# A change to a kernel

A Trainium2 kernel in Tile for eight cores. Each change is traced through the code before it is run; then its result is given, and at the end why.

## The inputs

From the reference program:

~~~python
kernel_name = 'mk_macaron_d2_jaxref_r8_6e575e'
~~~

The reference program's inputs, by name, type and shape, before any split over the cores:

~~~text
L0_attn_x: bfloat16 [1, 2048, 128]
L0_attn_Wq: bfloat16 [256, 128]
L0_attn_Wkv_down: bfloat16 [64, 128]
L0_attn_Wk_up: bfloat16 [256, 64]
L0_attn_Wv_up: bfloat16 [256, 64]
L0_attn_Wo: bfloat16 [128, 256]
L0_ffn_Wr: bfloat16 [128, 8]
L0_ffn_br: bfloat16 [8]
L0_ffn_W1: bfloat16 [8, 128, 512]
L0_ffn_b1: bfloat16 [8, 512]
L0_ffn_W2: bfloat16 [8, 512, 256]
L0_ffn_b2: bfloat16 [8, 256]
L0_ffn_W3: bfloat16 [8, 256, 128]
L0_ffn_b3: bfloat16 [8, 128]
L1_attn_Wqkv: bfloat16 [128, 384]
L1_attn_Wo: bfloat16 [128, 128]
L1_ffn_router_w: bfloat16 [32, 128]
L1_ffn_router_bias: bfloat16 [32]
L1_ffn_gate_w: bfloat16 [32, 128, 128]
L1_ffn_up_w: bfloat16 [32, 128, 128]
L1_ffn_down_w: bfloat16 [32, 128, 128]
L1_ffn_sgate_w: bfloat16 [512, 128]
L1_ffn_sup_w: bfloat16 [512, 128]
L1_ffn_sdown_w: bfloat16 [128, 512]
~~~

## The kernel

This version passes the check below.

~~~python
import numpy as np
import concourse.bass as bass
from concourse import mybir
BF = mybir.dt.bfloat16
F32 = mybir.dt.float32
FH = mybir.dt.float16
U32 = mybir.dt.uint32
ACT = mybir.ActivationFunctionType
ALU = mybir.AluOpType
AX = mybir.AxisListType
EV = (1, 3, 5, 7)
GROUPS = [list(range(8))]
SHIFT0 = 40.0
SC0 = 32 ** -0.5
SC1 = 8 ** -0.5
def input_shard_spec():
    m = ("core_a", "core_b", "hbm")
    return {
        "L0_attn_x": (None, m, None),
        "L1_ffn_gate_w": (m, None, None),
        "L1_ffn_up_w": (m, None, None),
        "L1_ffn_down_w": (m, None, None),
    }
def _consts():
    c = np.zeros((128, 152), np.float32)
    c[:, :128] = np.eye(128)
    c[np.arange(128), 128 + np.arange(128) // 8] = 1.0
    c[:, 144:152] = np.arange(8)
    return c
def _rope():
    inv = 1.0 / 10000.0 ** (np.arange(0, 8, 2, dtype=np.float32) / 8)
    fr = np.outer(np.arange(2048, dtype=np.float32), inv).astype(np.float32)
    emb = np.concatenate([fr, fr], -1)
    cos, sin = np.cos(emb), np.sin(emb)
    out = np.zeros((8, 128, 2, 2, 128), np.float32)
    for r in range(8):
        for a in range(2):
            tok = r * 256 + 2 * np.arange(128) + a
            for p in range(128):
                out[r, p, a, 0] = cos[tok, p % 8]
                out[r, p, a, 1] = sin[tok, p % 8]
    return out.reshape(8 * 128, 512)
class K:
    def __init__(self, tc, ins, outs, pools):
        self.tc, self.nc, self.ins, self.out = tc, tc.nc, ins, outs[0]
        self.wp, self.sp, self.pt, self.pp, self.dp = pools
    def sc(self):
        return self.pp.tile([128, 512], F32, tag="sc", name="sc", bufs=3)
    def acc(self):
        return self.pp.tile([128, 512], F32, tag="acc", name="acc", bufs=2)
    def good(self, l, slot, n):
        pass
    def misc(self, shape=(128, 512), dt=F32):
        return self.pp.tile(list(shape), dt, tag="misc", name="misc", bufs=3)
    def scm(self, shape=(128, 512), dt=F32):
        return self.pp.tile(list(shape), dt, tag="sc", name="scm", bufs=3)
    def const(self, shape, dt, name):
        return self.wp.tile(shape, dt, name=name, tag=name)
    def after(self, inst, anchor):
        self.tc.add_manual_dep(inst.ins, anchor.ins.name,
                               mybir.DependencyInfo(mybir.DependencyClass.NoSync, mybir.DependencyReason.DATA), reason="issue order")
        return inst
    def load(self):
        nc, ins = self.nc, self.ins
        pid = nc.gpsimd.partition_id()
        self.x = self.const([128, 2, 128], F32, "x")
        xb = self.const([128, 2, 128], BF, "xb")
        nc.sync.dma_start(out=xb[:], in_=ins["L0_attn_x"][0].rearrange("(p a) d -> p a d", a=2))
        cst = self.const([128, 152], F32, "cst")
        nc.scalar.dma_start(out=cst[:], in_=nc.inline_tensor(_consts(), name="cst_tab")[:, :])
        self.cst = cst
        self.idf = cst[:, 0:128]
        self.iota8 = cst[:, 144:152]
        self.bp = self.const([128, 896], BF, "bp")
        nc.vector.memset(self.bp[:], 0.0)
        self.mpad = [self.const([128, 128], FH, f"mpad{a}") for a in range(2)]
        for a in range(2):
            nc.vector.memset(self.mpad[a][:], 0.0)
        self.mhalf = self.const([128, 1], F32, "mhalf")
        nc.gpsimd.memset(self.mhalf[:], -0.5)
        self.wr = self.const([128, 8], BF, "wr")
        nc.sync.dma_start(out=self.wr[:], in_=ins["L0_ffn_Wr"][:, :])
        self.br = self.const([128, 8], BF, "br")
        nc.sync.dma_start(out=self.br[:], in_=ins["L0_ffn_br"][:].partition_broadcast(128))
        nc.scalar.dma_start(out=self.bp[0:8, 0:512], in_=ins["L0_ffn_b1"][:, :])
        nc.scalar.dma_start(out=self.bp[0:8, 512:768], in_=ins["L0_ffn_b2"][:, :])
        nc.scalar.dma_start(out=self.bp[0:8, 768:896], in_=ins["L0_ffn_b3"][:, :])
        self.w1 = self.const([128, 8, 512], BF, "w1")
        self.w2 = self.const([128, 8, 4, 256], BF, "w2")
        self.w3 = self.const([128, 8, 2, 128], BF, "w3")
        w1 = ins["L0_ffn_W1"].rearrange("e d f -> d e f")
        w2 = ins["L0_ffn_W2"].rearrange("e (p c) g -> p e c g", c=4)
        w3 = ins["L0_ffn_W3"].rearrange("e (p c) d -> p e c d", c=2)
        for i in range(2):
            nc.sync.dma_start(out=self.w1[:, 4 * i:4 * i + 4], in_=w1[:, 4 * i:4 * i + 4])
        def ld(q, shape, src, name):
            t = self.const(shape, BF, name)
            q.dma_start(out=t[:], in_=src)
            return t
        self.kvd = ld(nc.scalar, [64, 128], ins["L0_attn_Wkv_down"][:, :], "kvd")
        self.wq = ld(nc.scalar, [32, 8, 128], ins["L0_attn_Wq"].rearrange("(h i) d -> i h d", i=32), "wq")
        self.wku = ld(nc.scalar, [32, 8, 64], ins["L0_attn_Wk_up"].rearrange("(h i) d -> i h d", i=32), "wku")
        for i in range(4):
            nc.sync.dma_start(out=self.w2[:, 2 * i:2 * i + 2], in_=w2[:, 2 * i:2 * i + 2])
        nc.sync.dma_start(out=self.w3[:], in_=w3)
        self.raw = {}
        self.raw["g"] = ld(nc.sync, [128, 4, 128], ins["L1_ffn_gate_w"].rearrange("e h d -> h e d"), "rawg")
        self.raw["u"] = ld(nc.sync, [128, 4, 128], ins["L1_ffn_up_w"].rearrange("e h d -> h e d"), "rawu")
        self.raw["d"] = ld(nc.sync, [128, 4, 128], ins["L1_ffn_down_w"].rearrange("e d h -> d e h"), "rawd")
        self.wvu = ld(nc.sync, [32, 8, 64], ins["L0_attn_Wv_up"].rearrange("(h i) d -> i h d", i=32), "wvu")
        self.wo0 = ld(nc.sync, [128, 256], ins["L0_attn_Wo"][:, :], "wo0")
        self.rw = ld(nc.sync, [32, 128], ins["L1_ffn_router_w"][:, :], "rw")
        self.rb = ld(nc.sync, [128, 32], ins["L1_ffn_router_bias"][:].partition_broadcast(128), "rb")
        self.sraw = {}
        self.sraw["g"] = ld(nc.sync, [128, 4, 128], ins["L1_ffn_sgate_w"].rearrange("(s h) d -> h s d", s=4), "srawg")
        self.sraw["u"] = ld(nc.sync, [128, 4, 128], ins["L1_ffn_sup_w"].rearrange("(s h) d -> h s d", s=4), "srawu")
        self.sraw["d"] = ld(nc.sync, [128, 4, 128], ins["L1_ffn_sdown_w"].rearrange("d (s h) -> d s h", s=4), "srawd")
        self.wqkv = ld(nc.sync, [128, 384], ins["L1_attn_Wqkv"][:, :], "wqkv")
        self.wo1 = ld(nc.sync, [128, 128], ins["L1_attn_Wo"][:, :], "wo1")
        self.rope = self.const([128, 2, 2, 128], F32, "rope")
        self.pid = pid
        nc.vector.tensor_copy(self.x[:], xb[:])
        self.idb = self.const([128, 128], BF, "idb")
        nc.vector.tensor_copy(self.idb[:], self.idf)
        self.idh = self.const([128, 128], FH, "idh")
        nc.vector.tensor_copy(self.idh[:], self.idf)
        self.wr32 = self.const([128, 8], F32, "wr32")
        nc.vector.tensor_copy(self.wr32[:], self.wr[:])
        self.mine0 = [self.const([128, 194], FH, f"mine0{a}") for a in range(2)]
        self.mine1 = [self.const([128, 272], FH, f"mine1{a}") for a in range(2)]
        self.qp = [self.const([128, 8, 128], FH, f"qp{a}") for a in range(2)]
        self.lat = [self.const([128, 8, 194], FH, f"lat{a}") for a in range(2)]
        self.kv1 = [self.const([128, 8, 272], FH, f"kv1{a}") for a in range(2)]
        self.mineo = [self.const([128, 128], BF, f"mineo{a}") for a in range(2)]
        self.ev = self.const([128, 8, 2, 128], BF, "ev")
    def init1(self):
        nc = self.nc
        for a in range(2):
            for i in (nc.gpsimd.memset(self.mine0[a][64:128, 0:128], 1.0),
                      nc.gpsimd.memset(self.mine0[a][:, 192:194], 1.0),
                      nc.gpsimd.memset(self.qp[a][64:128], -SHIFT0 / 64)):
                self.after(i, self.lastpow)
    def init2(self):
        nc = self.nc
        tab = nc.inline_tensor(_rope(), name="rope_tab")
        p = self.lastpow
        self.after(nc.gpsimd.dma_start(out=self.rope[:].rearrange("p a b c -> p (a b c)"), in_=tab[bass.ds(self.pid * 128, 128), :]), p)
        for a in range(2):
            self.after(nc.gpsimd.memset(self.mine1[a][:, 128:272], 1.0), p)
        self.m16 = self.const([128, 16, 128], FH, "m16")
        self.after(nc.gpsimd.tensor_copy(self.m16[:], self.cst[:, 128:144].unsqueeze(2).to_broadcast([128, 16, 128])), p)
    def prep0(self):
        nc = self.nc
        self.kvdT = self.const([128, 64], BF, "kvdT")
        ps = self.misc((128, 1024), BF)
        nc.tensor.transpose(ps[:, 0:64], self.kvd[:], self.idb[0:64, 0:64])
        nc.vector.tensor_copy(self.kvdT[:], ps[:, 0:64])
        self.A2 = self.const([128, 8, 64], FH, "A2")
        pa = self.misc()
        for h in range(8):
            nc.tensor.matmul(pa[:, 64 * h:64 * h + 64], lhsT=self.wq[:, h, :], rhs=self.wku[:, h, :], start=True, stop=True)
        nc.vector.tensor_scalar_mul(self.A2[:], pa[:].rearrange("p (h c) -> p h c", h=8), SC0)
    def prep1(self):
        nc = self.nc
        po = self.misc((128, 1024), BF)
        for h in range(8):
            self.after(nc.tensor.transpose(po[0:32, 128 * h:128 * h + 128], self.wo0[:, 32 * h:32 * h + 32], self.idb[:]), self.anchor)
        woT = self.const([32, 8, 128], BF, "woT")
        nc.vector.tensor_copy(woT[:], po[0:32, :].rearrange("p (h d) -> p h d", h=8))
        self.B = self.const([128, 4, 128], FH, "B")
        for j in range(2):
            pb = self.misc()
            for c in range(4):
                h = 2 * c + j
                nc.tensor.matmul(pb[64 * j:64 * j + 64, 128 * c:128 * c + 128], lhsT=self.wvu[:, h, :], rhs=woT[:, h, :], start=True, stop=True)
            nc.vector.tensor_copy(self.B[64 * j:64 * j + 64].rearrange("p c d -> p (c d)"), pb[64 * j:64 * j + 64, :])
        self.wrot = self.const([128, 2, 16, 2, 4], BF, "wrot")
        wv = self.wqkv[:, 0:256].rearrange("p (s h b c) -> p (s h) b c", s=2, h=16, b=2)
        ro = self.wrot[:].rearrange("p s h b c -> p (s h) b c")
        self.after(nc.vector.tensor_scalar_mul(ro[:, :, 0, :], wv[:, :, 1, :], -1.0), self.anchord)
        self.after(nc.vector.tensor_copy(ro[:, :, 1, :], wv[:, :, 0, :]), self.anchord)
    def prep2(self):
        nc = self.nc
        ps = self.misc((128, 32), BF)
        self.after(nc.tensor.transpose(ps[:], self.rw[:], self.idb[0:32, 0:32]), self.anchor)
        self.rwT = self.const([128, 32], F32, "rwT")
        nc.vector.tensor_copy(self.rwT[:], ps[:])
        self.wT, self.wS = {}, {}
        own = {}
        for nm in ("g", "u", "d"):
            ps = self.misc((128, 4, 128), BF)
            for i in range(4):
                self.after(nc.tensor.transpose(ps[:, i, :], self.raw[nm][:, i, :], self.idb[:]), self.anchor)
            own[nm] = self.const([128, 4, 128], BF, "own" + nm)
            nc.vector.tensor_copy(own[nm][:], ps[:])
            yield 0.8
        for nm in ("g", "u", "d"):
            self.wT[nm] = self.const([128, 32, 128], BF, "wT" + nm)
            self.exchange(self.wT[nm][:].rearrange("p (r e) t -> p r (e t)", r=8), own[nm][:].rearrange("p e t -> p (e t)"))
            yield 2
        for nm in ("g", "u", "d"):
            ps = self.misc((128, 4, 128), BF)
            for i in range(4):
                self.after(nc.tensor.transpose(ps[:, i, :], self.sraw[nm][:, i, :], self.idb[:]), self.anchor)
            self.wS[nm] = self.const([128, 4, 128], BF, "wS" + nm)
            nc.vector.tensor_copy(self.wS[nm][:], ps[:])
            yield 0.8
    def W(self, nm, k):
        return self.wT[nm][:, k, :] if k < 32 else self.wS[nm][:, k - 32, :]
    def ln(self, a, dt):
        nc = self.nc
        x = self.x[:, a, :]
        st = self.sp.tile([128, 6], F32, tag="st", name="st")
        mv = self.sp.tile([128, 2], F32, tag="mv", name="mv")
        nc.vector.bn_stats(st[:], x)
        nc.vector.bn_aggr(mv[:], st[:])
        ve = self.sp.tile([128, 1], F32, tag="ve", name="ve")
        nc.vector.tensor_scalar_add(ve[:], mv[:, 1:2], 1e-5)
        rs = self.sp.tile([128, 1], F32, tag="rs", name="rs")
        self.lastpow = nc.gpsimd.tensor_tensor(rs[:], ve[:], self.mhalf[:], ALU.pow)
        xn = self.sp.tile([128, 128], dt, tag="xn" + ("f" if dt == F32 else "b"), name="xn")
        nc.vector.tensor_scalar(xn[:], x, mv[:, 0:1], rs[:], op0=ALU.subtract, op1=ALU.mult)
        return xn
    def ln_T(self, a, router, al):
        nc = self.nc
        xT = self.sp.tile([128, 128], FH, tag="xT", name="xT")
        if router:
            xn = self.ln(a, F32)
            ps = al((128, 128))
            nc.tensor.transpose(ps[:], xn[:], self.idf)
            x32 = self.sp.tile([128, 128], F32, tag="x32", name="x32")
            nc.vector.tensor_copy(x32[:], ps[:])
            nc.vector.tensor_copy(xT[:], x32[:])
            return xT, x32
        xn = self.ln(a, FH)
        ps = al((128, 128), FH)
        nc.tensor.transpose(ps[:], xn[:], self.idh[:])
        nc.vector.tensor_copy(xT[:], ps[:])
        return xT
    def f0(self, a, al):
        nc = self.nc
        xT, x32 = self.ln_T(a, True, al)
        yield 3
        pl = al((128, 8))
        nc.tensor.matmul(pl[:], lhsT=x32[:], rhs=self.wr32[:], start=True, stop=True)
        lg = self.sp.tile([128, 8], F32, tag="lg", name="lg")
        nc.vector.tensor_add(lg[:], pl[:], self.br[:])
        m8 = self.sp.tile([128, 8], F32, tag="m8", name="m8")
        nc.vector.max(m8[:], lg[:])
        i8 = self.sp.tile([128, 8], U32, tag="i8", name="i8")
        nc.vector.max_index(i8[:], m8[:], lg[:])
        f8 = self.sp.tile([128, 1], F32, tag="f8", name="f8")
        nc.vector.tensor_copy(f8[:], i8[:, 0:1])
        mp = self.mpad[a]
        nc.vector.tensor_scalar(mp[:, 0:8], self.iota8, f8[:], None, op0=ALU.is_equal)
        yield 1.5
        pt = al((128, 128), FH)
        nc.tensor.transpose(pt[:], mp[:], self.idh[:])
        mT = self.sp.tile([128, 128], FH, tag="mT", name="mT")
        nc.vector.tensor_copy(mT[:], pt[:])
        mb = self.sp.tile([128, 8, 128], FH, tag="mb", name="mb")
        for q in range(2):
            pb = al((128, 4, 128))
            for e in range(4):
                nc.tensor.matmul(pb[:, e, :], lhsT=mp[:, 4 * q + e:4 * q + e + 1].to_broadcast([128, 128]), rhs=self.idh[:], start=True, stop=True)
            nc.scalar.activation(mb[:, 4 * q:4 * q + 4], pb[:], ACT.Copy)
        xm = self.sp.tile([128, 8, 128], FH, tag="xm", name="xm")
        nc.vector.tensor_tensor(xm[:], xT[:].unsqueeze(1).to_broadcast([128, 8, 128]), mb[:], ALU.mult)
        yield 2
        p1 = al((128, 4, 128))
        w1 = self.w1[:].rearrange("p e (f c) -> p e c f", c=4)
        bp1 = self.bp[:, 0:512].rearrange("p (f c) -> p c f", c=4)
        for c in range(4):
            nc.tensor.matmul(p1[:, c, :], lhsT=bp1[:, c, :], rhs=mT[:], start=True, stop=False)
            for e in range(8):
                nc.tensor.matmul(p1[:, c, :], lhsT=w1[:, e, c, :], rhs=xm[:, e, :], start=False, stop=e == 7)
            yield 0.6
        h1 = self.sp.tile([128, 4, 128], FH, tag="h1", name="h1")
        nc.scalar.activation(h1[:], p1[:], ACT.Gelu)
        p2 = al((128, 2, 128))
        w2 = self.w2[:].rearrange("p e c (f k) -> p e c k f", k=2)
        bp2 = self.bp[:, 512:768].rearrange("p (f k) -> p k f", k=2)
        nc.tensor.matmul(p2[:, 0, :], lhsT=bp2[:, 0, :], rhs=mT[:], start=True, stop=False, skip_group_check=True)
        nc.tensor.matmul(p2[:, 1, :], lhsT=bp2[:, 1, :], rhs=mT[:], start=False, stop=False, skip_group_check=True)
        for q in range(4):
            h1m = self.sp.tile([128, 2, 4, 128], FH, tag="h1m", name="h1m", bufs=3)
            nc.vector.tensor_tensor(h1m[:], h1[:].unsqueeze(1).to_broadcast([128, 2, 4, 128]),
                                    mb[:, 2 * q:2 * q + 2].unsqueeze(2).to_broadcast([128, 2, 4, 128]), ALU.mult)
            for ee in range(2):
                e = 2 * q + ee
                for k in range(2):
                    for c in range(4):
                        nc.tensor.matmul(p2[:, k, :], lhsT=w2[:, e, c, k, :], rhs=h1m[:, ee, c, :], start=False,
                                         stop=e == 7 and c == 3, skip_group_check=True)
            yield 1.2
        h2 = self.sp.tile([128, 2, 128], FH, tag="h2", name="h2")
        nc.scalar.activation(h2[:], p2[:], ACT.Gelu)
        h2m = self.sp.tile([128, 8, 2, 128], FH, tag="h2m", name="h2m")
        nc.vector.tensor_tensor(h2m[:], h2[:].unsqueeze(1).to_broadcast([128, 8, 2, 128]),
                                mb[:].unsqueeze(2).to_broadcast([128, 8, 2, 128]), ALU.mult)
        yield 1.5
        py = al((128, 128))
        nc.tensor.matmul(py[:], lhsT=mT[:], rhs=self.bp[:, 768:896], start=True, stop=False)
        for e in range(8):
            for k in range(2):
                self.lastl3 = nc.tensor.matmul(py[:], lhsT=h2m[:, e, k, :], rhs=self.w3[:, e, k, :], start=False, stop=e == 7 and k == 1)
        self.lastres = nc.vector.scalar_tensor_tensor(self.x[:, a, :], py[:], 0.5, self.x[:, a, :], op0=ALU.mult, op1=ALU.add)
        yield 1.3
    def exchange(self, dst, src, pat="R p f -> S p R f"):
        with self.tc.collective(replica_groups=GROUPS, shared_outs=[dst], sems=1) as cc:
            (recv,) = cc.sems
            cc.remote_dma_broadcast_einops(dst, src, remote_sem=recv, repeat=pat)
            cc.wait_inc(recv, 16, acquire=[dst])
    def qkv0(self, a, al):
        nc = self.nc
        xT = self.ln_T(a, False, al)
        yield 3
        ps = al((128, 192))
        nc.tensor.matmul(ps[0:64, 0:128], lhsT=self.kvdT[:], rhs=xT[:], start=True, stop=True)
        nc.tensor.matmul(ps[:, 128:192], lhsT=xT[:], rhs=self.kvdT[:], start=True, stop=True)
        m = self.mine0[a]
        nc.vector.tensor_copy(m[0:64, 0:128], ps[0:64, 0:128])
        nc.vector.tensor_copy(m[:, 128:192], ps[:, 128:192])
        self.exchange(self.lat[a][:], m[:])
        qp = self.qp[a]
        for j in range(2):
            pq = al((64, 512))
            for i in range(4):
                nc.tensor.matmul(pq[:, 128 * i:128 * i + 128], lhsT=self.A2[:, 4 * j + i, :], rhs=xT[:], start=True, stop=True)
            nc.scalar.activation(qp[0:64, 4 * j:4 * j + 4].rearrange("p h t -> p (h t)"), pq[:], ACT.Copy)
            yield 0.7
    def attn0(self, a):
        nc = self.nc
        qp = self.qp[a]
        acc = [self.acc() for _ in range(2)]
        self.ac[a] = acc
        def score(n):
            kh, r, j = n // 16, n // 2 % 8, n % 2
            sc = self.sc()
            nc.tensor.matmul(sc[:], lhsT=self.lat[kh][:, r, 0:128],
                             rhs=qp[:, 4 * j:4 * j + 4].rearrange("p h t -> p (h t)"), start=True, stop=True)
            pT = self.pt.tile([128, 512], BF, tag="pT", name="pT")
            nc.scalar.activation(pT[:], sc[:], ACT.Exp)
            return pT
        def av(n, pT):
            kh, r, j = n // 16, n // 2 % 8, n % 2
            for i in range(4):
                nc.tensor.matmul(acc[j][:, 65 * i:65 * i + 65], lhsT=pT[:, 128 * i:128 * i + 128], rhs=self.lat[kh][:, r, 128:193],
                                 start=n < 2 and i == 0, stop=n >= 30, skip_group_check=True)
        yield from self.pipe(32, score, av)
    def pipe(self, n, score, av):
        q = []
        for k in range(n):
            q.append(score(k))
            if k >= 2:
                av(k - 2, q[k - 2])
            yield 0.5
        for k in (n - 2, n - 1):
            av(k, q[k])
    def tail0(self, a, al):
        nc = self.nc
        acc = self.ac[a]
        rl = self.sp.tile([128, 2, 4], F32, tag="rl", name="rl")
        o = self.sp.tile([128, 2, 4, 64], FH, tag="o0", name="o0")
        for j in range(2):
            av = acc[j][:, 0:260].rearrange("p (i c) -> p i c", c=65)
            self.good(av[:, :, 64], 2 * a + j, 4)
            nc.vector.reciprocal(rl[:, j], av[:, :, 64])
            nc.vector.tensor_tensor(o[:, j], av[:, :, 0:64], rl[:, j].unsqueeze(2).to_broadcast([128, 4, 64]), ALU.mult)
        of = o[:].rearrange("p j i c -> p (j i c)")
        pt = al((128, 4, 128), FH)
        for c in range(4):
            nc.tensor.transpose(pt[:, c, :], of[:, 128 * c:128 * c + 128], self.idh[:])
        oT = self.sp.tile([128, 4, 128], FH, tag="oT", name="oT")
        nc.vector.tensor_copy(oT[:], pt[:])
        py = al((128, 128))
        for c in range(4):
            nc.tensor.matmul(py[:], lhsT=oT[:, c, :], rhs=self.B[:, c, :], start=c == 0, stop=c == 3)
        nc.vector.tensor_add(self.x[:, a, :], py[:], self.x[:, a, :])
        yield 2.5
    def f1(self, a, al, last=False, silu=True):
        nc = self.nc
        xT, x32 = self.ln_T(a, True, al)
        yield 3
        pl = al((128, 32))
        nc.tensor.matmul(pl[:], lhsT=x32[:], rhs=self.rwT[:], start=True, stop=True)
        lg = self.sp.tile([128, 32], F32, tag="lg1", name="lg1")
        nc.vector.tensor_add(lg[:], pl[:], self.rb[:])
        m8 = self.sp.tile([128, 8], F32, tag="m8", name="m8")
        nc.vector.max(m8[:], lg[:])
        nm = self.sp.tile([128, 1], F32, tag="nm", name="nm")
        nc.vector.tensor_scalar_mul(nm[:], m8[:, 0:1], -1.0)
        ex = self.sp.tile([128, 32], F32, tag="ex", name="ex")
        z = self.sp.tile([128, 1], F32, tag="z", name="z")
        nc.scalar.activation(ex[:], lg[:], ACT.Exp, bias=nm[:], accum_out=z[:])
        es = self.sp.tile([128, 32], F32, tag="es", name="es")
        s = self.sp.tile([128, 1], F32, tag="s", name="s")
        nc.vector.scalar_tensor_tensor(es[:], lg[:], m8[:, 3:4], ex[:], op0=ALU.is_ge, op1=ALU.mult, accum_out=s[:])
        dn = self.sp.tile([128, 1], F32, tag="dn", name="dn")
        nc.vector.scalar_tensor_tensor(dn[:], z[:], 1e-12, s[:], op0=ALU.mult, op1=ALU.max)
        rd = self.sp.tile([128, 1], F32, tag="rd", name="rd")
        nc.vector.reciprocal(rd[:], dn[:])
        w = self.sp.tile([128, 32], FH, tag="w", name="w")
        nc.vector.tensor_scalar_mul(w[:], es[:], rd[:])
        pw = al((32, 128), FH)
        nc.tensor.transpose(pw[:], w[:], self.idh[:])
        wT = self.sp.tile([32, 128], FH, tag="wT", name="wT")
        nc.vector.tensor_copy(wT[:], pw[:])
        wd = self.dp.tile([32, 128], FH, tag="wd", name="wd")
        nc.sync.dma_start(out=wd[:], in_=wT[:])
        wb = self.wp.tile([128, 32, 128], FH, tag=f"wb{a}", name="wb")
        for i in range(2):
            nc.sync.dma_start(out=wb[:, 16 * i:16 * i + 16].rearrange("p e t -> p (e t)"),
                              in_=wd[16 * i:16 * i + 16].rearrange("e t -> (e t)").partition_broadcast(128))
        sg = self.sp.tile([128, 36, 128], FH, tag="sg", name="sg")
        def up(g):
            v = sg[:, 4 * g:4 * g + 4]
            pu = al((128, 4, 128))
            for i in range(4):
                nc.tensor.matmul(pu[:, i, :], lhsT=self.W("u", 4 * g + i), rhs=xT[:], start=True, stop=True)
            if silu and g in EV:
                us = self.sp.tile([128, 4, 128], FH, tag="us", name="us", bufs=2)
                nc.scalar.activation(us[:], pu[:], ACT.Copy)
                nc.vector.tensor_tensor(v, us[:], v, ALU.mult)
            else:
                nc.vector.tensor_tensor(v, pu[:], v, ALU.mult)
        yield 2
        for g in range(9):
            v = sg[:, 4 * g:4 * g + 4]
            pg = self.scm((128, 4, 128)) if silu else al((128, 4, 128))
            for i in range(4):
                nc.tensor.matmul(pg[:, i, :], lhsT=self.W("g", 4 * g + i), rhs=xT[:], start=True, stop=True)
            if silu:
                nc.scalar.activation(v, pg[:], ACT.Silu)
                if g:
                    up(g - 1)
            else:
                th = self.sp.tile([128, 4, 128], F32, tag="th", name="th", bufs=2)
                nc.scalar.activation(th[:], pg[:], ACT.Tanh, scale=0.5)
                nc.vector.scalar_tensor_tensor(v, th[:], 1.0, pg[:], op0=ALU.add, op1=ALU.mult)
                up(g)
                yield 1.3
        if silu:
            yield 6
            up(8)
        yield 1.5
        for g in range(8):
            v = sg[:, 4 * g:4 * g + 4]
            eng = nc.gpsimd if g in (0, 4) else nc.vector
            eng.tensor_tensor(v, wb[:, 4 * g:4 * g + 4], v, ALU.mult)
        yield 2.5
        py = al((128, 128))
        for i, k in enumerate(list(range(32, 36)) + [4 * g + i for g in (1, 2, 3, 5, 6, 7, 0, 4) for i in range(4)]):
            nc.tensor.matmul(py[:], lhsT=sg[:, k, :], rhs=self.W("d", k), start=i == 0, stop=i == 35)
        xv = self.x[:, a, :]
        ov = self.mineo[a][:] if last else xv
        nc.vector.scalar_tensor_tensor(ov, py[:], 0.5 if silu else 0.25, xv, op0=ALU.mult, op1=ALU.add)
        if last:
            self.exchange(self.ev[:, :, a, :], self.mineo[a][:])
            nc.sync.dma_start(out=self.out[0].rearrange("(r p a) d -> a p r d", r=8, a=2)[a], in_=self.ev[:, :, a, :])
        yield 2.5
    def qkv1(self, a, al):
        nc = self.nc
        xT = self.ln_T(a, False, al)
        yield 2.5
        ps = al((128, 2, 2, 128))
        for s in range(2):
            nc.tensor.matmul(ps[:, 0, s, :], lhsT=self.wqkv[:, 128 * s:128 * s + 128], rhs=xT[:], start=True, stop=True)
            nc.tensor.matmul(ps[:, 1, s, :], lhsT=self.wrot[:, s].rearrange("p h b c -> p (h b c)"), rhs=xT[:], start=True, stop=True)
        t1 = self.sp.tile([128, 2, 128], F32, tag="t1", name="t1")
        t2 = self.sp.tile([128, 2, 128], F32, tag="t2", name="t2")
        nc.vector.tensor_tensor(t1[:], ps[:, 0], self.rope[:, a, 0].unsqueeze(1).to_broadcast([128, 2, 128]), ALU.mult)
        nc.vector.tensor_tensor(t2[:], ps[:, 1], self.rope[:, a, 1].unsqueeze(1).to_broadcast([128, 2, 128]), ALU.mult)
        m = self.mine1[a]
        nc.vector.tensor_add(m[:, 0:128], t1[:, 1], t2[:, 1])
        pv = al((128, 128))
        nc.tensor.matmul(pv[:], lhsT=xT[:], rhs=self.wqkv[:, 256:384], start=True, stop=True)
        nc.vector.tensor_copy(m[:, 128:272].rearrange("p (h c) -> p h c", c=9)[:, :, 0:8], pv[:].rearrange("p (h c) -> p h c", c=8))
        self.exchange(self.kv1[a][:], m[:])
        qT = self.sp.tile([128, 128], FH, tag="qT", name="qT")
        nc.vector.tensor_add(qT[:], t1[:, 0], t2[:, 0])
        qm = self.sp.tile([128, 16, 128], FH, tag="qm", name="qm")
        for eng, i0, n in ((nc.vector, 0, 12), (nc.gpsimd, 12, 4)):
            eng.tensor_tensor(qm[:, i0:i0 + n], qT[:].unsqueeze(1).to_broadcast([128, n, 128]), self.m16[:, i0:i0 + n], ALU.mult)
        self.qm[a] = qm
        yield 2.5
    def attn1(self, a, kh):
        nc = self.nc
        kv = self.kv1[kh]
        qm = self.qm[a]
        if kh == 0:
            self.ac[a] = self.acc()
        acc = self.ac[a]
        def score(n):
            r, b = n // 4, n % 4
            sc = self.sc()
            nc.tensor.matmul(sc[:], lhsT=kv[:, r, 0:128], rhs=qm[:, 4 * b:4 * b + 4].rearrange("p h t -> p (h t)"), start=True, stop=True)
            pT = self.pt.tile([128, 512], BF, tag="pT", name="pT")
            nc.scalar.activation(pT[:], sc[:], ACT.Exp, scale=SC1)
            return pT
        def av(n, pT):
            r, b = n // 4, n % 4
            for i in range(4):
                h = 4 * b + i
                nc.tensor.matmul(acc[:, 9 * h:9 * h + 9], lhsT=pT[:, 128 * i:128 * i + 128],
                                 rhs=kv[:, r, 128 + 9 * h:128 + 9 * h + 9],
                                 start=kh == 0 and r == 0 and h == 0, stop=kh == 1 and r == 7, skip_group_check=True)
        yield from self.pipe(32, score, av)
    def tail1(self, a, al):
        nc = self.nc
        acc = self.ac[a]
        av = acc[:, 0:144].rearrange("p (h c) -> p h c", c=9)
        self.good(av[:, :, 8], 4 + a, 16)
        rl = self.sp.tile([128, 16], F32, tag="rl1", name="rl1")
        nc.vector.reciprocal(rl[:], av[:, :, 8])
        o = self.sp.tile([128, 16, 8], FH, tag="o1", name="o1")
        nc.vector.tensor_tensor(o[:], av[:, :, 0:8], rl[:].unsqueeze(2).to_broadcast([128, 16, 8]), ALU.mult)
        pt = al((128, 128), FH)
        nc.tensor.transpose(pt[:], o[:].rearrange("p h c -> p (h c)"), self.idh[:])
        oT = self.sp.tile([128, 128], FH, tag="oT1", name="oT1")
        nc.vector.tensor_copy(oT[:], pt[:])
        py = al((128, 128))
        nc.tensor.matmul(py[:], lhsT=oT[:], rhs=self.wo1[:], start=True, stop=True)
        nc.vector.tensor_add(self.x[:, a, :], py[:], self.x[:, a, :])
        yield 2.5
    def prep(self):
        self.init1()
        self.prep0()
        yield 1
    def prepb(self):
        self.init2()
        self.prep1()
        yield 2
        yield from self.prep2()
    def mark(self):
        self.anchor = self.lastl3
        self.anchord = self.lastres
        yield 0.1
    def run(self):
        self.qm, self.ac = {}, {}
        self.load()
        junk = self.const([128, 512], BF, "junk")
        nc = self.nc
        nc.vector.memset(junk[:], 0.0)
        pj = self.scm()
        for _ in range(14):
            nc.tensor.matmul(pj[:], lhsT=junk[:, 0:128], rhs=junk[:], start=True, stop=True)
        m, s = self.misc, self.scm
        T = {
            "Z": ([], lambda: []),
            "F0": ([("Z", 0)], lambda: [self.f0(0, m), self.mark(), self.qkv0(0, m)]),
            "F1": ([("Z", 8)], lambda: [self.f0(1, s), self.qkv0(1, s)]),
            "P0": ([("Z", 8)], lambda: [self.prep()]),
            "P": ([("F0", 0)], lambda: [self.prepb()]),
            "A0": ([("F0", 2), ("F1", 0)], lambda: [self.attn0(0)]),
            "A1": ([("A0", 0)], lambda: [self.attn0(1)]),
            "C0": ([("A0", 0), ("P", 0)], lambda: [self.tail0(0, m), self.f0(0, m), self.f1(0, m), self.qkv1(0, m)]),
            "C1": ([("A1", 0)], lambda: [self.tail0(1, m), self.f0(1, m), self.f1(1, m), self.qkv1(1, m)]),
            "B0": ([("C0", 3), ("A1", 0)], lambda: [self.attn1(0, 0)]),
            "B1": ([("C1", 3), ("B0", 0)], lambda: [self.attn1(0, 1)]),
            "B2": ([("B1", 0)], lambda: [self.attn1(1, 0), self.attn1(1, 1)]),
            "D0": ([("B1", 0)], lambda: [self.tail1(0, m), self.f1(0, m, True, False)]),
            "D1": ([("B2", 0)], lambda: [self.tail1(1, m), self.f1(1, m, True)]),
        }
        with self.tc.manual_schedule(engines={mybir.EngineType.Activation}):
            self.sched(T)
    def sched(self, T):
        done, live = {}, {}
        while len(done) < len(T):
            for k, (deps, mk) in T.items():
                if k not in done and k not in live and all(d in done for d, _ in deps):
                    live[k] = [max([done[d] + o for d, o in deps] + [0.0]), mk(), 0]
            k = min(live, key=lambda n: live[n][0])
            st = live[k]
            try:
                if not st[1]:
                    done[k] = st[0]
                    del live[k]
                    continue
                st[0] += next(st[1][st[2]])
            except StopIteration:
                st[2] += 1
                if st[2] == len(st[1]):
                    done[k] = st[0]
                    del live[k]
def kernel(tc, ins, outs):
    with (
        tc.tile_pool(name="wp", bufs=1) as wp,
        tc.tile_pool(name="sp", bufs=2) as sp,
        tc.tile_pool(name="pt", bufs=5) as pt,
        tc.tile_pool(name="pp", bufs=1, space=bass.MemoryType.PSUM) as pp,
        tc.tile_pool(name="dp", bufs=2, space=bass.MemoryType.DRAM) as dp,
    ):
        K(tc, ins, outs, (wp, sp, pt, pp, dp)).run()
~~~

## The check

Each version is built for the chip and then run in the instruction-level simulator with its race detector on. The run must end, and the outputs must be finite and agree with the reference within bounds. A version can fail by a data race, a semaphore race, a deadlock, NaN or inf, wrong values, a read of memory that it has not written, or a refusal by the build. The simulator fills memory that was never written with NaN and refuses most reads of bytes that still belong to an earlier tile. Tile gives a tile its slot at its first write; tiles of one tag take their slots in the order in which the code first writes them, while other ready work may be reordered; a deadlock over slots is found when the kernel is built.

## Change 1, to the kernel above

~~~diff
--- before.py
+++ after.py
@@ -13,6 +13,7 @@
 SHIFT0 = 40.0
 SC0 = 32 ** -0.5
 SC1 = 8 ** -0.5
+LMIN, LMAX = 1e-30, 1e25
 def input_shard_spec():
     m = ("core_a", "core_b", "hbm")
     return {
@@ -43,13 +44,29 @@
 class K:
     def __init__(self, tc, ins, outs, pools):
         self.tc, self.nc, self.ins, self.out = tc, tc.nc, ins, outs[0]
+        self.safe = False
         self.wp, self.sp, self.pt, self.pp, self.dp = pools
     def sc(self):
         return self.pp.tile([128, 512], F32, tag="sc", name="sc", bufs=3)
     def acc(self):
         return self.pp.tile([128, 512], F32, tag="acc", name="acc", bufs=2)
-    def good(self, l, slot, n):
-        pass
+    def good(self, rl, off, n):
+        if self.safe:
+            return
+        nc = self.nc
+        c = self.sp.tile([128, 16], F32, tag="gc", name="gc")
+        nc.gpsimd.tensor_scalar(c[:, 0:n], rl, LMIN, LMAX, op0=ALU.max, op1=ALU.min)
+        nc.gpsimd.tensor_tensor(self.flag[:, off:off + n], c[:, 0:n], rl, ALU.is_equal)
+    def verdict(self):
+        nc = self.nc
+        self.exchange(self.flags[:], self.flag[:])
+        ps = self.pp.tile([128, 512], F32, tag="acc", name="pf", bufs=2)
+        nc.tensor.matmul(ps[0:1, 0:384], lhsT=self.idone[:], rhs=self.flags[:].rearrange("p r c -> p (r c)"), start=True, stop=True)
+        n = self.sp.tile([1, 1], F32, tag="nbad", name="nbad")
+        nc.vector.tensor_reduce(n[:], ps[0:1, 0:384], AX.X, ALU.add)
+        self.bad = self.const([1, 1], mybir.dt.int32, "bad")
+        nc.vector.tensor_scalar(self.bad[:], n[:], float(384 * 128), None, op0=ALU.not_equal)
+        yield 0.1
     def misc(self, shape=(128, 512), dt=F32):
         return self.pp.tile(list(shape), dt, tag="misc", name="misc", bufs=3)
     def scm(self, shape=(128, 512), dt=F32):
@@ -131,6 +148,10 @@
         self.qp = [self.const([128, 8, 128], FH, f"qp{a}") for a in range(2)]
         self.lat = [self.const([128, 8, 194], FH, f"lat{a}") for a in range(2)]
         self.kv1 = [self.const([128, 8, 272], FH, f"kv1{a}") for a in range(2)]
+        self.flag = self.const([128, 48], FH, "flag")
+        self.flags = self.const([128, 8, 48], FH, "flags")
+        self.idone = self.const([128, 1], FH, "idone")
+        nc.gpsimd.memset(self.idone[:], 1.0)
         self.mineo = [self.const([128, 128], BF, f"mineo{a}") for a in range(2)]
         self.ev = self.const([128, 8, 2, 128], BF, "ev")
     def init1(self):
@@ -348,6 +369,62 @@
                 nc.tensor.matmul(acc[j][:, 65 * i:65 * i + 65], lhsT=pT[:, 128 * i:128 * i + 128], rhs=self.lat[kh][:, r, 128:193],
                                  start=n < 2 and i == 0, stop=n >= 30, skip_group_check=True)
         yield from self.pipe(32, score, av)
+    def safe_attn(self, nh, scale, lhs, kf, rhs4, vf, width, acc):
+        nc = self.nc
+        m = self.sp.tile([128, 16], F32, tag="sm", name="sm")
+        for h in range(nh):
+            mx = self.sp.tile([128, 4], F32, tag="smx", name="smx")
+            for g in range(4):
+                sc = self.sc()
+                nc.tensor.matmul(sc[:], lhsT=lhs(h), rhs=rhs4(g // 2, g % 2), start=True, stop=True)
+                nc.vector.tensor_reduce(mx[:, g:g + 1], sc[:], AX.X, ALU.max)
+            nc.vector.tensor_reduce(m[:, h:h + 1], mx[:], AX.X, ALU.max, negate=True)
+        for j in range(nh // 4):
+            dg = self.sp.tile([128, 4, 128], F32, tag="th", name="dg", bufs=2)
+            for i in range(4):
+                nc.vector.tensor_scalar_mul(dg[:, i, :], self.idf, m[:, 4 * j + i:4 * j + i + 1])
+            for n in range(16):
+                kh, r = n // 8, n % 8
+                sc = self.sc()
+                for i in range(4):
+                    v = sc[:, 128 * i:128 * i + 128]
+                    nc.tensor.matmul(v, lhsT=kf(kh, r), rhs=lhs(4 * j + i), start=True, stop=False)
+                    nc.tensor.matmul(v, lhsT=self.ones32[:], rhs=dg[:, i, :], start=False, stop=True)
+                pT = self.pt.tile([128, 512], BF, tag="pT", name="pT")
+                nc.scalar.activation(pT[:], sc[:], ACT.Exp, scale=scale)
+                for i in range(4):
+                    dst, first = acc(4 * j + i)
+                    nc.tensor.matmul(dst, lhsT=pT[:, 128 * i:128 * i + 128], rhs=vf(4 * j + i, kh, r),
+                                     start=n == 0 and first, stop=n == 15, skip_group_check=True)
+        yield 0.1
+    def attn0s(self, a):
+        acc = self.ac[a] = [self.acc() for _ in range(2)]
+        return self.safe_attn(
+            8, 1.0, lambda h: self.qp[a][0:64, h, :], lambda kh, r: self.lat[kh][0:64, r, 0:128],
+            lambda kh, g: self.lat[kh][0:64, 4 * g:4 * g + 4, 0:128], lambda h, kh, r: self.lat[kh][:, r, 128:193], 65,
+            lambda h: (acc[h // 4][:, 65 * (h % 4):65 * (h % 4) + 65], h % 4 == 0))
+    def attn1s(self, a):
+        acc = self.ac[a] = self.acc()
+        return self.safe_attn(
+            16, SC1, lambda h: self.qm[a][:, h, :], lambda kh, r: self.kv1[kh][:, r, 0:128],
+            lambda kh, g: self.kv1[kh][:, 4 * g:4 * g + 4, 0:128], lambda h, kh, r: self.kv1[kh][:, r, 128 + 9 * h:137 + 9 * h], 9,
+            lambda h: (acc[:, 9 * h:9 * h + 9], h == 0))
+    def run_safe(self):
+        nc = self.nc
+        self.safe = True
+        m = self.misc
+        xb = self.const([128, 2, 128], BF, "xb")
+        nc.sync.dma_start(out=xb[:], in_=self.ins["L0_attn_x"][0].rearrange("(p a) d -> p a d", a=2))
+        nc.vector.tensor_copy(self.x[:], xb[:])
+        self.ones32 = self.const([128, 128], F32, "ones32")
+        nc.vector.memset(self.ones32[:], 1.0)
+        steps = [(lambda a=a, f=f: f(a)) for f in (
+            lambda a: self.f0(a, m), lambda a: self.qkv0(a, m), self.attn0s, lambda a: self.tail0(a, m),
+            lambda a: self.f0(a, m), lambda a: self.f1(a, m), lambda a: self.qkv1(a, m), self.attn1s,
+            lambda a: self.tail1(a, m), lambda a: self.f1(a, m, True)) for a in range(2)]
+        for st in steps:
+            for _ in st():
+                pass
     def pipe(self, n, score, av):
         q = []
         for k in range(n):
@@ -364,9 +441,9 @@
         o = self.sp.tile([128, 2, 4, 64], FH, tag="o0", name="o0")
         for j in range(2):
             av = acc[j][:, 0:260].rearrange("p (i c) -> p i c", c=65)
-            self.good(av[:, :, 64], 2 * a + j, 4)
             nc.vector.reciprocal(rl[:, j], av[:, :, 64])
             nc.vector.tensor_tensor(o[:, j], av[:, :, 0:64], rl[:, j].unsqueeze(2).to_broadcast([128, 4, 64]), ALU.mult)
+        self.good(rl[:].rearrange("p j i -> p (j i)"), 8 * a, 8)
         of = o[:].rearrange("p j i c -> p (j i c)")
         pt = al((128, 4, 128), FH)
         for c in range(4):
@@ -510,11 +587,11 @@
         nc = self.nc
         acc = self.ac[a]
         av = acc[:, 0:144].rearrange("p (h c) -> p h c", c=9)
-        self.good(av[:, :, 8], 4 + a, 16)
         rl = self.sp.tile([128, 16], F32, tag="rl1", name="rl1")
         nc.vector.reciprocal(rl[:], av[:, :, 8])
         o = self.sp.tile([128, 16, 8], FH, tag="o1", name="o1")
         nc.vector.tensor_tensor(o[:], av[:, :, 0:8], rl[:].unsqueeze(2).to_broadcast([128, 16, 8]), ALU.mult)
+        self.good(rl[:], 16 + 16 * a, 16)
         pt = al((128, 128), FH)
         nc.tensor.transpose(pt[:], o[:].rearrange("p h c -> p (h c)"), self.idh[:])
         oT = self.sp.tile([128, 128], FH, tag="oT1", name="oT1")
@@ -560,10 +637,13 @@
             "B1": ([("C1", 3), ("B0", 0)], lambda: [self.attn1(0, 1)]),
             "B2": ([("B1", 0)], lambda: [self.attn1(1, 0), self.attn1(1, 1)]),
             "D0": ([("B1", 0)], lambda: [self.tail1(0, m), self.f1(0, m, True, False)]),
-            "D1": ([("B2", 0)], lambda: [self.tail1(1, m), self.f1(1, m, True)]),
+            "D1": ([("B2", 0)], lambda: [self.tail1(1, m), self.verdict(), self.f1(1, m, True)]),
         }
         with self.tc.manual_schedule(engines={mybir.EngineType.Activation}):
             self.sched(T)
+        bad = nc.values_load(self.bad[:], min_val=0, max_val=1)
+        with self.tc.If(bad != 0):
+            self.run_safe()
     def sched(self, T):
         done, live = {}, {}
         while len(done) < len(T):
~~~

### Trace

1. The hunks, in order.
- `LMIN, LMAX` are constants.
- `good` becomes two GpSimd operations into `gc` and `flag`. `verdict` adds an exchange into `flags`, a matmul into tile `pf` of PSUM tag `acc`, a reduction and `bad`.
- `load` adds `flag` [128,48], `flags` [128,8,48] and `idone` [128,1].
- `safe_attn`, `attn0s`, `attn1s` and `run_safe` use tags `sm`, `smx`, `sc`, `th`, `pT`, `acc`, `ones32` and a second `xb`.
- `tail0` and `tail1` move `good` after the reciprocal and pass `rl`.
- `D1` gains `verdict`; `run` gains `values_load` and `tc.If`.

2. Are the new GpSimd operands legal? The old position would have handed `av`, a PSUM view, to `good`; the Trainium skill's PSUM page says GpSimd cannot touch PSUM. The new calls pass `rl[:].rearrange("p j i -> p (j i)")` and `rl[:]`, both SBUF F32 written by `nc.vector.reciprocal`. `c` is SBUF F32 and `flag` SBUF FH. The operand question closes on `rl` being a tile of `self.sp`.

3. Is all of `flag` written before it is sent? `tail0` writes 8a to 8a+8: columns 0-7 and 8-15. `tail1` writes 16+16a onwards: 16-31 and 32-47. That is 48 of 48. In code order, `D0` goes live when `B1` ends and calls `tail1(0)` first, while `D1` waits for `B2`, whose 64 steps of 0.5 come after `B1`. So all four calls precede `verdict`.

4. Are the flags 1 on ordinary data? `max` with 1e-30 then `min` with 1e25 returns `rl` unchanged inside the range, so `is_equal` gives 1.0, exact in FH. In layer 0 the shift is 64 rows of -40/64, so a sum is 2048·e^-40, near 1e-14, times a factor set by the scores, and for modest scores `rl` is near 1e14. Layer 1 has no shift and its `rl` is near 1/2048 for modest scores. Both lie well inside the range.

5. The verdict count: `idone` is memset to 1.0 over 128 partitions, and the matmul gives 384 columns of 128. The reduction is 384·128 = 49152, exact in F32, equal to `float(384 * 128)`. `not_equal` gives 0, so `bad` is 0. The matmul writes `ps[0:1, 0:384]` and only that row is read. 384 F32 values are 1536 bytes, within one 2 KiB bank.

6. The slot for `pf`: tag `acc` has two. The earlier tenants are `attn1(0)`'s tile, read last by `tail1(0)`, and `attn1(1)`'s, read last by `tail1(1)`. Both tails come before `verdict` in the code, so a slot frees. `verdict` has no ScalarE instruction, so the manual Activation order gains nothing to cross.

7. The exchange of `flags`: destination [128,8,48], source [128,48], the same pattern as `lat`. `acquire=[dst]` sits between the arrival and the matmul. `flags` has no earlier reader or writer. All eight cores reduce the same 8 by 48 columns, so they take the same branch.

8. Space. The passing total: `wp` 130668 bytes, `sp` 73600 (33728 doubled, plus three `h1m` of 2048), `pt` 5120; together 209388. The limit is about 208 KiB. Growth: `flag` 96, `flags` 768, `idone` 2, `bad` 4, `ones32` 512, `gc` 128, `nbad` 8, `sm` 128, `smx` 32, in all 1678. `dg` has the 2048 bytes of `th`, and the second `xb` reuses its tag. The new total is 211066, leaving about 1,700. Rounding small tiles to 32 bytes costs roughly 800 more, which still fits. Rounding to 128 would already have put the passing kernel over, near 214000, so it cannot be the rule.

9. PSUM: `sc` 3, `acc` 2, `misc` 3 is eight banks, and no new tag appears in `pp`.

10. Does the safe path deadlock when built? The comprehension runs `f` outer and `a` inner, so the order is `attn0s(0)`, `attn0s(1)`, `tail0(0)`, `tail0(1)`. `attn0s(0)` takes both `acc` slots; `attn0s(1)` wants two more before `tail0(0)` releases any. Its first AV matmul stalls, with up to five `pT` and three `sc` held. `tail0(0)` needs `rl`, `o0`, `oT` and `misc`, none held by `attn0s(1)`, and reads only the finished accumulators of a=0. It is other ready work and may be scheduled ahead, which frees both slots. There is no cycle: nothing in `tail0(0)` reads a result of `attn0s(1)`. Layer 1 needs one `acc` per `attn1s`, two in all. This closes by reordering.

11. Other tags there: `smx` lives within one head; `dg` has two buffers and is consumed per j; `sm` has two and the third comes at `attn1s(0)`, after the first is dead. `qm[0]` and `qm[1]` take the two `qm` slots that the main path's attention has finished with. `wb0` and `wb1` are rewritten only after the previous `f1` of that a.

12. Are the safe matmuls legal? `lhs(h)` is [64,128] FH, and `rhs4` is [64,4,128] with row step 194, 512 elements against `sc[:]` [128,512]. The element counts agree, though the out is 2-D and the rhs 3-D; whether the builder compares dimension by dimension is not printed. `kf` [64,128] against `lhs` gives [128,128]. `ones32` and `dg` are both F32 with K=128. Each 128-column group opens with `start=True` and closes with `stop=True` before the next opens, so a cleared bit harms no open group. `acc` columns reach 260 and 144, with one `start` per bank at n=0.

13. Reads in the safe path: `lat` is filled by `exchange`, `qm` by `qkv1`, `ones32` by memset, and `m` column by column before `dg`. `m` holds the negated maximum, and the group adds it before `Exp`, so the algebra is that of softmax. `mine0`, `mine1` and the shift rows keep their earlier fills; `safe_attn` reads rows 0:64 of `qp`.

14. Collectives and an output DMA sit inside `tc.If`. Tile schedules the block as one unit, and `bad` is written by VectorE before `values_load`. Whether the builder accepts a collective in a conditional is not shown. With `bad` = 0 the block is skipped and the output is the main path's, whose arithmetic is unchanged.

15. Weighing: no certain fault was met. The remaining risks are build refusals inside the conditional: the 3-D moving operand of step 12 and the exchanges of step 14. The riskiest new access is the third `acc` tile in `attn0s(1)`, closed by `tail0(0)`, whose `nc.vector.reciprocal(rl[:, j], av[:, :, 64])` depends only on a=0. The forecast is a pass.

Verdict before the run: it passes the check (chance of passing: 66 in 100).

### Result

The version was refused by the build.

~~~text
AssertionError: tensor_tensor on nc.gpsimd: is_equal with in0 dt.float32, in1 dt.float32 and out dt.float16 has no Pool-engine datapath: with a floating-point out the Pool engine runs only pow, or add, subtract and mult on floating-point inputs (neuron-cc: NCC_IBIR766 "the Pool engine only supports pow/add/subtract/mult for float TensorTensor", or NCC_IXCG966 / NCC_IXCG083 when in0 is a 32- or 64-bit integer); use nc.vector.tensor_tensor
~~~

## Trying a fix

The message refuses a tensor_tensor on nc.gpsimd: `is_equal` with two float32 inputs and a float16 output. With a floating-point output the Pool engine runs only pow, add, subtract and mult in this form. The change introduced one such call, the last line of `good`: `c` and `rl` are F32, `self.flag` is FH. `tail0(0)` reaches it first. The preceding `nc.gpsimd.tensor_scalar` with max and min was already issued when the second line was refused. The remaining nc.gpsimd.tensor_tensor calls use pow in `ln` and mult in `f1` and `qkv1`, all admitted. This repair computes the same exact 1.0 or 0.0 on an engine that has the comparison in `tensor_tensor`; a subtraction alone would alter what `verdict` counts. VectorE is the engine that the message names, and it already runs `is_equal` in `f0`.

~~~diff
--- before.py
+++ after.py
@@ -57,5 +57,5 @@
         c = self.sp.tile([128, 16], F32, tag="gc", name="gc")
         nc.gpsimd.tensor_scalar(c[:, 0:n], rl, LMIN, LMAX, op0=ALU.max, op1=ALU.min)
-        nc.gpsimd.tensor_tensor(self.flag[:, off:off + n], c[:, 0:n], rl, ALU.is_equal)
+        nc.vector.tensor_tensor(self.flag[:, off:off + n], c[:, 0:n], rl, ALU.is_equal)
     def verdict(self):
         nc = self.nc
~~~

The comparison leaves the Pool engine, so the refused form is gone, with the same flags and no byte added. VectorE now waits for GpSimd's clamp, which waits only for the reciprocal, so no cycle arises. The remaining risk is what the refusal hid: the conditional's exchanges, the moving operand `rhs4` of three dimensions, the third `acc` tile of `attn0s(1)`, and about 1,700 spare bytes before rounding. Those weigh heavily, yet none is a certain fault. Chance of passing: 57 in 100.

The patched version passed the check.

The run confirms that the build accepts the comparison on VectorE and the conditional block; the patched version was not run on a chip. With `bad` at 0 by steps 4 and 5, the values of the safe path stay unproven. The patch cures the fault and gives up only Pool's share of that comparison. The forecast's "which waits only for the reciprocal" is false: `gc` has two slots and four tiles, so `tail1`'s clamps also wait for earlier comparisons.

## Why change 1 failed

The rule comes from the build's message: the Pool engine admits a `tensor_tensor` by its ALU operation together with its dtypes, and a comparison that writes a floating-point tile is outside the set. Before the change `good` was `pass`, so no comparison was issued on GpSimd, and those in `f0` and `f1` ran on `nc.vector`.

On a chip. The build refuses this version, so no program exists and nothing reaches a chip.

The trace in hindsight. Step 2 went wrong. It asked whether "the new GpSimd operands" are legal, checked the memory and dtypes of `rl`, `c` and `flag`, and left out the ALU operation. It closed with "The operand question closes on `rl` being a tile of `self.sp`", as if an SBUF float operand made any operation legal on that engine. Step 4 then computed what `is_equal` yields without asking which engine runs it.

The printed code held a hint: every other GpSimd `tensor_tensor` uses `ALU.pow` or `ALU.mult`, so this comparison had no precedent there.

Step 15 placed the remaining build risks inside the conditional, but the refused line is traced on the main path, because `good` returns at once when `self.safe` is set. Neither the `acc` slots of step 10, nor the moving operand of step 12, nor the collectives in `tc.If` of step 14 stopped the build of the patched version, which keeps those lines.

To carry over. When a change puts a `tensor_tensor` on GpSimd, check its ALU operation together with the dtypes, not only the memory of its operands: with a floating-point output the message allows only `pow`, or `add`, `subtract` and `mult` on floating-point inputs.
